# Start-up reordering: second tile's activation split moved from GpSimd to ScalarE and VectorE, first up-projection blocks of two tiles interleaved on TensorE, next input loads issued earlier

A Trainium2 kernel in raw Bass, reviewed for correctness before it was run.

## The reference

~~~python
import numpy as np
import jax
import jax.numpy as jnp
def _softmax(x, axis=-1):
    return jax.nn.softmax(x, axis=axis)
def _gelu(x):
    return jax.nn.gelu(x, approximate=True)
def _silu(x):
    return jax.nn.silu(x)
def _sigmoid(x):
    return jax.nn.sigmoid(x)
def _layernorm(x, axis=-1, eps=1e-05):
    m = jnp.mean(x, axis=axis, keepdims=True)
    v = jnp.var(x, axis=axis, keepdims=True)
    return (x - m) / jnp.sqrt(v + eps)
def _scatter_add(tgt, idx, src, axis=0):
    return tgt.at[idx].add(src)
def _segment_sum(src, seg, n):
    return jax.ops.segment_sum(src, seg, n)
kernel_name = 'mk_cond_seq_d1_seqx_r4_389f8b'
def setup_inputs(seed: int=0):
    np.random.seed(seed)
    _w = jnp.asarray
    def _rec_inputs():
        import jax
        import jax.numpy as jnp
        _rk = jax.random.key(seed)
        x = -0.0003929 + 0.9999 * jax.random.normal(jax.random.fold_in(_rk, 1), (32, 256, 256), jnp.float32)
        _lenS = 256 - jax.random.randint(jax.random.fold_in(_rk, 7), (32,), 0, max(1, 256 // 4) + 1, jnp.int32)
        _lenS2 = 256 - jax.random.randint(jax.random.fold_in(_rk, 8), (32,), 0, max(1, 256 // 4) + 1, jnp.int32)
        cond_256 = -0.0209273 + 1.04763 * jax.random.normal(jax.random.fold_in(_rk, 11), (32, 64), jnp.float32)
        return (x, cond_256)
    x, cond_256 = _rec_inputs()
    def _L0_cond_setup():
        import jax, jax.numpy as jnp
        import numpy as np
        EPS = 1e-06
        def act_quant(x):
            scale = 127.0 / jnp.clip(jnp.max(jnp.abs(x), axis=-1, keepdims=True), 1e-05, None)
            return jnp.clip(jnp.round(x * scale), -128.0, 127.0) / scale
        def weight_quant(w):
            scale = 1.0 / jnp.clip(jnp.mean(jnp.abs(w)), 1e-05, None)
            return jnp.clip(jnp.round(w * scale), -1.0, 1.0) / scale
        key = jax.random.key(seed)
        k0, k1, k2, k3, k4 = jax.random.split(key, 5)
        B, S, D, FF, C = (4, 1024, 256, 1024, 64)
        return {'x': jax.random.normal(k0, (B, S, D), jnp.float32), 'cond': jax.random.normal(k1, (B, C), jnp.float32), 'norm_w': jax.random.normal(k2, (D, C), jnp.float32) * 0.02, 'up_w': jax.random.normal(k3, (2 * FF, D), jnp.float32) * 0.02, 'down_w': jax.random.normal(k4, (D, FF), jnp.float32) * 0.02}
    _L0_cond_all = _L0_cond_setup()
    _L0_cond_in = {k: v for k, v in _L0_cond_all.items() if k in ('norm_w', 'up_w', 'down_w')}
    del _L0_cond_all
    return {'x': x, 'cond_256': cond_256, 'L0_cond_norm_w': _L0_cond_in['norm_w'], 'L0_cond_up_w': _L0_cond_in['up_w'], 'L0_cond_down_w': _L0_cond_in['down_w']}
def reference(x, cond_256, L0_cond_norm_w, L0_cond_up_w, L0_cond_down_w):
    import jax
    import jax.numpy as jnp
    def _L0_cond_ref(x, cond, norm_w, up_w, down_w):
        import jax, jax.numpy as jnp
        import numpy as np
        EPS = 1e-06
        def act_quant(x):
            scale = 127.0 / jnp.clip(jnp.max(jnp.abs(x), axis=-1, keepdims=True), 1e-05, None)
            return jnp.clip(jnp.round(x * scale), -128.0, 127.0) / scale
        def weight_quant(w):
            scale = 1.0 / jnp.clip(jnp.mean(jnp.abs(w)), 1e-05, None)
            return jnp.clip(jnp.round(w * scale), -1.0, 1.0) / scale
        scale = cond @ norm_w.T + 1.0
        ms = jnp.mean(x * x, axis=-1, keepdims=True)
        h = x * (scale[:, None, :] * jax.lax.rsqrt(ms + EPS))
        u = h @ up_w.T
        val, gate = jnp.split(u, 2, axis=-1)
        h = val * jax.nn.gelu(gate, approximate=False)
        hq = h + jax.lax.stop_gradient(act_quant(h) - h)
        wq = down_w + jax.lax.stop_gradient(weight_quant(down_w) - down_w)
        y = hq @ wq.T
        return y + x
    x = _L0_cond_ref(x, cond_256, L0_cond_norm_w, L0_cond_up_w, L0_cond_down_w)
    return x
_drawn_inputs = setup_inputs
def setup_inputs(seed=0):
    import zlib
    import numpy as np
    out = dict(_drawn_inputs(seed))
    spreads = {}
    factors = {'cond_256': 8.0, 'L0_cond_norm_w': 8.0}
    for name, (base, spread) in spreads.items():
        noise = np.random.default_rng([zlib.crc32(name.encode()), seed]).standard_normal(out[name].shape)
        drawn = base * np.exp(spread * noise) if base else spread * noise
        out[name] = jnp.asarray(drawn.astype(out[name].dtype))
    for name, factor in factors.items():
        out[name] = (out[name] * factor).astype(out[name].dtype)
    return out
~~~

## The kernel before

This version passed the check below.

~~~python
from contextlib import ExitStack
import concourse.bass as bass
from concourse import mybir
P = 128
def build(nc, x, x_t, cond_norm, up_w_t, down_w_t, out):
    fp32, fp32r, bf16, i16 = mybir.dt.float32, mybir.dt.float32r, mybir.dt.bfloat16, mybir.dt.int16
    ALU, ACT, AX = mybir.AluOpType, mybir.ActivationFunctionType, mybir.AxisListType
    B, _, _, D = x.shape
    D = x.shape[3]
    TPB = x.shape[2]
    C = cond_norm.shape[0]
    KD = D // P
    NP = up_w_t.shape[0]
    W = up_w_t.shape[4]
    FF = NP * W
    KF = FF // P
    TILES = B * TPB
    UNIT = 4
    UNITS = TILES // UNIT
    RMS_EPS = 1e-6
    CLIP = 1e-5
    ROUND = 1.5 * 2.0 ** 23
    ctx = ExitStack()
    with ctx:
        def sb(name, shape, dt):
            return ctx.enter_context(nc.sbuf_tensor(name, shape, dt))
        def ps(name, shape, dt):
            return ctx.enter_context(nc.psum_tensor(name, shape, dt))
        def sem(name):
            return ctx.enter_context(nc.semaphore(name))
        up_raw = sb("up_raw", [P, NP * 2, KD, W], fp32)
        up_hi = sb("up_hi", [P, NP * 2, KD, W], fp32r)
        up_lo = sb("up_lo", [P, NP * 2, KD, W], fp32r)
        down_raw = sb("down_raw", [P, KF, D], fp32)
        down_tmp = sb("down_tmp", [P, KF, D], fp32)
        down_t = sb("down_t", [P, KF, D], bf16)
        cond_norm_sb = sb("cond_norm_sb", [C, B + D], fp32)
        warm = sb("warm", [P, 256], bf16)
        scale_t = sb("scale_t", [P, KD, B], fp32)
        ones = sb("ones", [P, P], fp32)
        ident = sb("ident", [P, P], bf16)
        minus_half = sb("minus_half", [P, 1], fp32)
        rms_eps = sb("rms_eps", [P, 1], fp32)
        abs_sum = sb("abs_sum", [P, 1], fp32)
        mean_abs = sb("mean_abs", [P, 1], fp32)
        down_scale = sb("down_scale", [P, 1], fp32)
        x_all = sb("x_all", [P, B, TPB, D], fp32)
        xt_in = [sb(f"xt_in{i}", [P, KD, TPB, P], fp32) for i in range(2)]
        scaled = [sb(f"scaled{i}", [P, KD, P], fp32) for i in range(2)]
        a_hi = [sb(f"a_hi{i}", [P, KD, P], fp32r) for i in range(UNIT)]
        a_lo = [sb(f"a_lo{i}", [P, KD, P], fp32r) for i in range(UNIT)]
        squares = [sb(f"squares{i}", [P, D], fp32) for i in range(2)]
        mean_sq = sb("mean_sq", [P, UNIT], fp32)
        mean_sq_eps = sb("mean_sq_eps", [P, UNIT], fp32)
        rstd = sb("rstd", [P, UNIT], fp32)
        gelu = [sb(f"gelu{i}", [P, W], fp32) for i in range(NP)]
        h = [sb(f"h{i}", [P, FF], fp32) for i in range(2)]
        h_max = sb("h_max", [P, UNIT], fp32)
        last_max = sb("last_max", [P, 3], fp32)
        q_step = sb("q_step", [P, UNIT], fp32)
        q_scale = sb("q_scale", [P, UNIT], fp32)
        y_scale = sb("y_scale", [P, 2 * UNIT], fp32)
        q_rounded = [sb(f"q_rounded{i}", [P, FF], fp32) for i in range(2)]
        q = [sb(f"q{i}", [P, FF], bf16) for i in range(2)]
        q_t = [sb(f"q_t{i}", [P, KF, P], bf16) for i in range(2 * UNIT)]
        y_sb = [sb(f"y_sb{i}", [P, TPB, D], fp32) for i in range(4)]
        p_gate = [ps(f"p_gate{i}", [P, W], fp32) for i in range(NP)]
        p_val = [ps(f"p_val{i}", [P, W], fp32) for i in range(NP)]
        p_y = [ps(f"p_y{i}", [P, 512], fp32) for i in range(4)]
        scale_bank = [p_y[0], p_y[3]]
        TAIL = TILES - UNIT - 3
        p_tail = [p_y[1], p_y[2], p_y[3], p_y[0], p_gate[0], p_val[0]]
        p_last = [p_gate[1][:, :].bitcast(bf16), p_val[1][:, :].bitcast(bf16)]
        HALF = FF // 2
        LAST_AT = TILES - 2
        COLS = D // 2
        last_bank = [p_y[1], p_y[2]]
        def y_bank(u, j):
            static = isinstance(u, int) and UNIT * u + j >= TAIL
            return p_tail[UNIT * u + j - TAIL] if static else p_y[j % 2]
        up_in = [sem(f"up_in{i}") for i in range(NP * 2 * KD)]
        down_in = sem("down_in")
        cond_norm_in = sem("cond_norm_in")
        warm_ready = sem("warm_ready")
        xt_landed = [sem(f"xt_landed{i}") for i in range(2)]
        x_landed = [sem(f"x_landed{i}") for i in range(2)]
        stored = [sem(f"stored{i}") for i in range(4)]
        consts_ready = sem("consts_ready")
        ident_ready = sem("ident_ready")
        pool_step = sem("pool_step")
        dve_step = sem("dve_step")
        last_step = sem("last_step")
        last_rounded = sem("last_rounded")
        last_q = [sem(f"last_q{i}") for i in range(2)]
        last_qt = [sem(f"last_qt{i}") for i in range(2)]
        last_qt_ready = [sem(f"last_qt_ready{i}") for i in range(2)]
        scale_done = sem("scale_done")
        scale_ready = sem("scale_ready")
        up_hi_ready = sem("up_hi_ready")
        up_lo_ready = sem("up_lo_ready")
        abs_ready = sem("abs_ready")
        total_done = sem("total_done")
        ternary_step = sem("ternary_step")
        down_ready = sem("down_ready")
        y_scale_ready = sem("y_scale_ready")
        first_a_ready = sem("first_a_ready")
        a_ready = sem("a_ready")
        a_hi_ready = sem("a_hi_ready")
        squares_done = sem("squares_done")
        rstd_ready = sem("rstd_ready")
        gate_done = sem("gate_done")
        val_done = sem("val_done")
        gelu_done = sem("gelu_done")
        h_done = sem("h_done")
        q_rounded_ready = sem("q_rounded_ready")
        q_ready = sem("q_ready")
        qt_landed = [sem(f"qt_landed{i}") for i in range(2 * UNIT)]
        y_done = sem("y_done")
        y_ready = sem("y_ready")
        def slot(u, j):
            return (j + UNIT, 1) if isinstance(u, int) and u == UNITS - 1 else (j, u + 1)
        def downs_at(j, first, last):
            if first or j % TPB:
                return 0
            return TPB if not last else int(j == 0)
        def early(t, c):
            return t + TPB * c
        def y_slot(u, i):
            return i + 2 if isinstance(u, int) and u == UNITS - 1 else i
        def units(eng, body, last=None):
            body(0, True)
            with eng.Fori(1, UNITS) as u:
                body(u, False)
        block = ctx.enter_context(nc.Block())
        @block.sync
        def _(sp):
            def load_xt(u, i):
                sp.dma_start(xt_in[i][:, :, :, :].rearrange("p k j q -> p (k j q)"),
                             x_t[bass.ds(2 * u + i, 1)].rearrange("b p k j q -> p (b k j q)")).then_inc(xt_landed[i], 16)
            def load_x(u, i):
                b = 2 * u + i
                sp.dma_start(x_all[:, bass.ds(b, 1), :, :],
                             x[bass.ds(b, 1)].rearrange("b p j d -> p b j d")).then_inc(x_landed[i], 16)
            def store(u, i):
                b = 2 * u + i
                n = y_slot(u, i)
                sp.wait_ge(y_ready, UNIT * u + TPB * i + TPB)
                sp.dma_start(out[bass.ds(b, 1)].rearrange("b p j d -> p b j d"),
                             y_sb[n][:, :, :].rearrange("p (b j) d -> p b j d", b=1)).then_inc(stored[n], 16)
            tiles = sp.alloc_register("tiles")
            def transpose(u, j):
                count = UNIT * u + j + 1
                if not isinstance(u, int):
                    sp.reg_mov(tiles, count)
                    count = tiles
                sp.wait_ge(q_ready, 1)
                sp.wait_ge(q_ready, count)
                n, _ = slot(u, j)
                sp.dma_start_transpose(q_t[n][:, :, :], q[j % 2][:, :]).then_inc(qt_landed[n], 16)
            def load_up(c, k):
                sp.dma_start(up_raw[:, c, k, :], up_w_t[c // 2, c % 2, :, k, :]).then_inc(up_in[c * KD + k], 16)
            load_up(0, 0)
            load_xt(0, 0)
            load_up(0, 1)
            load_up(1, 0)
            load_up(1, 1)
            load_x(0, 0)
            for c in (2, 3):
                for k in range(KD):
                    load_up(c, k)
            load_xt(0, 1)
            sp.dma_start(down_raw[:, :, :], down_w_t).then_inc(down_in, 16)
            load_x(0, 1)
            def unit(u, first, last):
                for j in range(UNIT):
                    i = j // TPB
                    if j >= 1:
                        transpose(u, j - 1)
                    elif not first:
                        transpose(u - 1, UNIT - 1)
                    if j % TPB == 0 and not first and not last:
                        store(u - 1, i)
                    if j % TPB == TPB - 1 and not last:
                        if first and j == 1:
                            sp.wait_ge(first_a_ready, 1)
                        sp.wait_ge(a_ready, UNIT * u + j)
                        sp.wait_ge(squares_done, UNIT * u + j)
                        load_xt(u + 1, i)
                        load_x(u + 1, i)
            unit(0, True, False)
            with sp.Fori(1, UNITS - 1) as u:
                unit(u, False, False)
            unit(UNITS - 1, False, True)
            store(UNITS - 2, 0)
            store(UNITS - 2, 1)
            store(UNITS - 1, 0)
            sp.wait_ge(y_ready, TILES - 1)
            sp.dma_start(out[B - 1, :, 0, :], y_sb[3][:, 0, :]).then_inc(stored[3], 16)
            sp.wait_ge(y_ready, TILES + 1)
            sp.dma_start(out[B - 1, :, 1, COLS:D], y_sb[3][:, 1, COLS:D]).then_inc(stored[3], 16)
            for i in range(2):
                sp.wait_ge(stored[i], 16 * UNITS)
            sp.wait_ge(stored[2], 16)
            sp.wait_ge(stored[3], 16 * 3)
        @block.gpsimd
        def _(pool):
            pool.dma_start(cond_norm_sb[:, :], cond_norm).then_inc(cond_norm_in, 16)
            pool.memset(ones[:, :], 1.0).then_inc(consts_ready, 1)
            pool.memset(minus_half[:, :], -0.5).then_inc(pool_step, 1)
            pool.memset(rms_eps[:, :], RMS_EPS).then_inc(pool_step, 1)
            pool.memset(ident[:, :], 0.0).then_inc(pool_step, 1)
            pool.wait_ge(pool_step, 3)
            pool.affine_select(out=ident[:, :], in_=ident[:, :], compare_op=ALU.not_equal, fill=1.0, base=0,
                               pattern=[[-1, P]], channel_multiplier=1).then_inc(ident_ready, 1)
            pool.wait_ge(scale_ready, KD)
            BEFORE, PER_TILE = 3 + 2 + 2, 3
            def mean(t, j):
                pool.wait_ge(squares_done, t + 1)
                pool.tensor_tensor(mean_sq_eps[:, j:j + 1], mean_sq[:, j:j + 1], rms_eps[:, :],
                                   ALU.add).then_inc(pool_step, 1)
            def root(j, step):
                pool.wait_ge(pool_step, step)
                pool.tensor_tensor(rstd[:, j:j + 1], mean_sq_eps[:, j:j + 1], minus_half[:, :],
                                   ALU.pow).then_inc(rstd_ready, 1)
            def product(u, j):
                i, half = j // TPB, j % TPB
                scale = scale_t[:, :, bass.ds(2 * u + i, 1)].to_broadcast([P, KD, P])
                pool.tensor_tensor(scaled[j % 2][:, :, :], xt_in[i][:, :, half, :], scale,
                                   ALU.mult).then_inc(pool_step, 1)
                pool.tensor_tensor(a_hi[j][:, :, :], xt_in[i][:, :, half, :], scale,
                                   ALU.mult).then_inc(pool_step, 1)
            def low_part(j, step):
                pool.wait_ge(pool_step, step)
                pool.tensor_tensor(a_lo[j][:, :, :], scaled[j % 2][:, :, :], a_hi[j][:, :, :].bitcast(fp32),
                                   ALU.subtract).then_inc(a_ready, 1)
            pool.wait_ge(xt_landed[0], 16)
            product(0, 1)
            low_part(1, 5)
            mean(0, 0)
            root(0, 6)
            mean(1, 1)
            root(1, 7)
            for j in range(TPB, UNIT):
                if j % TPB == 0:
                    pool.wait_ge(xt_landed[j // TPB], 16)
                product(0, j)
                low_part(j, BEFORE + PER_TILE * (j - 2) + 2)
                mean(j, j)
                root(j, BEFORE + PER_TILE * (j - 2) + 3)
            with pool.Fori(1, UNITS) as u:
                for j in range(UNIT):
                    t = UNIT * u + j
                    step = BEFORE + PER_TILE * (t - 2)
                    if j % TPB == 0:
                        pool.wait_ge(xt_landed[j // TPB], 16 * (u + 1))
                    pool.wait_ge(val_done, NP * (t - 2))
                    mean(t, j)
                    product(u, j)
                    low_part(j, step + 3)
                    root(j, step + 3)
        @block.scalar
        def _(act):
            def square(u, j, first=False):
                if not (first and j < 2):
                    act.wait_ge(squares_done, UNIT * u + j - 1)
                i = j // TPB
                if j % TPB == 0:
                    act.wait_ge(x_landed[i], 16 * (u + 1))
                b = 2 * u + i
                act.activation(squares[j % 2][:, :], x_all[:, bass.ds(b, 1), j % TPB, :].rearrange("p b d -> p (b d)"), ACT.Square,
                               scale=D ** -0.5, accum_out=mean_sq[:, j:j + 1]).then_inc(squares_done, 1)
            def integers(u, j, first):
                t = UNIT * u + j
                act.wait_ge(q_rounded_ready, t + 1)
                if not (first and j < 2):
                    before = (u, j - 2) if j >= 2 else (u - 1, j - 2 + UNIT)
                    n, count = slot(*before)
                    act.wait_ge(qt_landed[n], 16 * count)
                act.activation(q[j % 2][:, :], q_rounded[j % 2][:, :], ACT.Copy, bias=-ROUND).then_inc(q_ready, 1)
            def high_part(c, k):
                act.wait_ge(up_in[c * KD + k], 16)
                act.activation(up_hi[:, c, k, :], up_raw[:, c, k, :], ACT.Copy).then_inc(up_hi_ready, 1)
            def early_gelu(t, c):
                n = early(t, c)
                act.wait_ge(rstd_ready, t + 1)
                act.wait_ge(gate_done, n + 1)
                if c:
                    act.wait_ge(h_done, n - 1)
                act.activation(gelu[t][:, :], p_gate[t][:, :], ACT.Gelu,
                               scale=rstd[:, t:t + 1]).then_inc(gelu_done, 1)
            act.preload_act_table(ACT.Gelu)
            for c in range(2):
                for k in range(KD):
                    high_part(c, k)
            square(0, 0, True)
            square(0, 1, True)
            high_part(2, 0)
            early_gelu(0, 0)
            high_part(2, 1)
            high_part(3, 0)
            high_part(3, 1)
            early_gelu(1, 0)
            early_gelu(0, 1)
            act.wait_ge(down_in, 16)
            act.activation(down_tmp[:, :, :], down_raw[:, :, :], ACT.Abs, accum_out=abs_sum[:, :]).then_inc(abs_ready, 1)
            square(0, 2)
            early_gelu(1, 1)
            integers(0, 0, True)
            square(0, 3)
            def unit(u, first, last=False):
                for j in range(TPB if first else 0, UNIT):
                    t = UNIT * u + j
                    act.wait_ge(rstd_ready, t + 1)
                    for c in range(NP):
                        act.wait_ge(gate_done, NP * t + c + 1)
                        act.wait_ge(h_done, NP * (t - 1) + c + 1)
                        act.activation(gelu[c][:, :], p_gate[c][:, :], ACT.Gelu,
                                       scale=rstd[:, j:j + 1]).then_inc(gelu_done, 1)
                        if c == 0 and j >= 1:
                            integers(u, j - 1, first)
                        elif c == 0:
                            integers(u - 1, UNIT - 1, False)
                    if first and j == TPB:
                        act.wait_ge(ternary_step, 4)
                        act.activation(down_t[:, :, :], down_tmp[:, :, :], ACT.Copy, bias=-ROUND).then_inc(down_ready, 1)
                    if j + 2 < UNIT:
                        square(u, j + 2)
                    elif not last:
                        square(u + 1, j + 2 - UNIT)
            unit(0, True)
            with act.Fori(1, UNITS - 1) as u:
                unit(u, False)
            unit(UNITS - 1, False, last=True)
            act.wait_ge(last_rounded, 1)
            n, count = slot(UNITS - 1, UNIT - 3)
            act.wait_ge(qt_landed[n], 16 * count)
            act.activation(q[1][:, 0:HALF], q_rounded[1][:, 0:HALF], ACT.Copy, bias=-ROUND).then_inc(last_q[0], 1)
            act.wait_ge(last_qt[0], 1)
            act.activation(q_t[-1][:, 0:KF // 2, :], p_last[0][:, 0:HALF].rearrange("p (k t) -> p k t", t=P),
                           ACT.Copy).then_inc(last_qt_ready[0], 1)
            act.wait_ge(y_ready, TILES)
            act.dma_start(out[B - 1, :, 1, 0:COLS], y_sb[3][:, 1, 0:COLS]).then_inc(stored[3], 16)
        @block.vector
        def _(dve):
            nc.vector.memset(warm[:, :], 1.0).then_inc(warm_ready, 1)
            for i in range(2):
                dve.sem_inc(stored[i], 16)
            for k in range(KD):
                dve.wait_ge(scale_done, k + 1)
                nc.vector.tensor_scalar(scale_t[:, k, :], scale_bank[k][:, 0:B], 1.0, None,
                                        ALU.add).then_inc(scale_ready, 1)
            dve.wait_ge(xt_landed[0], 16)
            for k in range(KD):
                dve.wait_ge(scale_ready, k + 1)
                nc.vector.tensor_scalar(a_hi[0][:, k, :], xt_in[0][:, k, 0, :], scale_t[:, k, 0:1], None,
                                        ALU.mult).then_inc(a_hi_ready, 1)
            dve.wait_ge(a_hi_ready, KD)
            for k in range(KD):
                last_low = nc.vector.scalar_tensor_tensor(a_lo[0][:, k, :], xt_in[0][:, k, 0, :], scale_t[:, k, 0:1],
                                                          a_hi[0][:, k, :].bitcast(fp32),
                                                          op0=ALU.mult, op1=ALU.subtract)
            last_low.then_inc(first_a_ready, 1)
            def low_part(c, k):
                dve.wait_ge(up_hi_ready, c * KD + k + 1)
                nc.vector.tensor_tensor(up_lo[:, c, k, :], up_raw[:, c, k, :], up_hi[:, c, k, :].bitcast(fp32),
                                        ALU.subtract).then_inc(up_lo_ready, 1)
            def early_h(t, c):
                n = early(t, c)
                dve.wait_ge(rstd_ready, t + 1)
                dve.wait_ge(val_done, n + 1)
                dve.wait_ge(gelu_done, n + 1)
                nc.vector.scalar_tensor_tensor(h[t][:, c * W:(c + 1) * W], p_val[t][:, :], rstd[:, t:t + 1],
                                               gelu[t][:, :], op0=ALU.mult, op1=ALU.mult).then_inc(h_done, 1)
            def ternary(stage):
                if stage == 0:
                    dve.wait_ge(total_done, 1)
                    nc.vector.tensor_scalar(mean_abs[:, :], p_y[1][:, 0:1], 1.0 / (FF * D), CLIP,
                                            ALU.mult, ALU.max).then_inc(ternary_step, 1)
                    dve.wait_ge(ternary_step, 1)
                    nc.vector.reciprocal(down_scale[:, :], mean_abs[:, :]).then_inc(ternary_step, 1)
                    dve.wait_ge(ternary_step, 2)
                    nc.vector.tensor_scalar(down_tmp[:, :, :], down_raw[:, :, :], down_scale[:, 0:1], ROUND,
                                            ALU.mult, ALU.add).then_inc(ternary_step, 1)
                if stage == 1:
                    dve.wait_ge(ternary_step, 3)
                    nc.vector.tensor_scalar(down_tmp[:, :, :], down_tmp[:, :, :], ROUND + 1.0, ROUND - 1.0,
                                            ALU.min, ALU.max).then_inc(ternary_step, 1)
            PER_TILE = 3
            def finish(u, j):
                i, half = j // TPB, j % TPB
                t = UNIT * u + j
                dve.wait_ge(y_done, t + 1)
                dve.wait_ge(y_scale_ready, t + 1)
                n, m = y_slot(u, i), slot(u, j)[0]
                if half == 0 and n == i:
                    dve.wait_ge(stored[i], 16 * (u + 1))
                nc.vector.scalar_tensor_tensor(y_sb[n][:, half, :], y_bank(u, j)[:, 0:D], y_scale[:, m:m + 1],
                                               x_all[:, bass.ds(2 * u + i, 1), half, :].rearrange("p b d -> p (b d)"),
                                               op0=ALU.mult, op1=ALU.add).then_inc(y_ready, 1)
            def last_quantised(t, s):
                j = t % UNIT
                dve.wait_ge(h_done, NP * (t + 1))
                nc.vector.tensor_reduce(last_max[:, 2:3], h[s][:, HALF:FF], axis=AX.X, op=ALU.max,
                                        apply_absolute_value=True).then_inc(last_step, 1)
                dve.wait_ge(last_step, 3)
                nc.vector.tensor_scalar(q_step[:, j:j + 1], last_max[:, 2:3], last_max[:, 1:2], 1.0 / 127.0,
                                        ALU.max, ALU.mult).then_inc(last_step, 1)
                dve.wait_ge(last_step, 4)
                nc.vector.reciprocal(q_scale[:, j:j + 1], q_step[:, j:j + 1]).then_inc(last_step, 1)
                finish(TAIL // UNIT, TAIL % UNIT)
                dve.wait_ge(q_ready, t - 1)
                dve.wait_ge(last_step, 5)
                for half, done in ((0, last_rounded), (1, last_step)):
                    cols = slice(half * HALF, (half + 1) * HALF)
                    nc.vector.tensor_scalar(q_rounded[s][:, cols], h[s][:, cols], q_scale[:, j:j + 1], ROUND,
                                            ALU.mult, ALU.add).then_inc(done, 1)
                m = slot(t // UNIT, j)[0]
                nc.vector.tensor_scalar(y_scale[:, m:m + 1], q_step[:, j:j + 1], mean_abs[:, 0:1], None,
                                        ALU.mult).then_inc(y_scale_ready, 1)
                n, count = slot(t // UNIT, j - 2)
                dve.wait_ge(qt_landed[n], 16 * count)
                dve.wait_ge(last_step, 6)
                nc.vector.tensor_scalar(q[s][:, HALF:FF], q_rounded[s][:, HALF:FF], ROUND, None,
                                        ALU.subtract).then_inc(last_q[1], 1)
            def quantised(u, j, t):
                s = j % 2
                step = PER_TILE * t
                is_early = isinstance(u, int) and u == 0 and j < TPB
                if is_early:
                    dve.wait_ge(h_done, early(j, NP - 1) + 1)
                else:
                    dve.wait_ge(h_done, NP * (t + 1))
                nc.vector.tensor_reduce(h_max[:, j:j + 1], h[s][:, :], axis=AX.X, op=ALU.max,
                                        apply_absolute_value=True).then_inc(dve_step, 1)
                dve.wait_ge(dve_step, step + 1)
                nc.vector.tensor_scalar(q_step[:, j:j + 1], h_max[:, j:j + 1], CLIP, 1.0 / 127.0,
                                        ALU.max, ALU.mult).then_inc(dve_step, 1)
                dve.wait_ge(dve_step, step + 2)
                nc.vector.reciprocal(q_scale[:, j:j + 1], q_step[:, j:j + 1]).then_inc(dve_step, 1)
                if not is_early:
                    dve.wait_ge(q_ready, t - 1)
                dve.wait_ge(dve_step, step + 3)
                nc.vector.tensor_scalar(q_rounded[s][:, :], h[s][:, :], q_scale[:, j:j + 1], ROUND,
                                        ALU.mult, ALU.add).then_inc(q_rounded_ready, 1)
            def rescale(u, j):
                m = slot(u, j)[0]
                nc.vector.tensor_scalar(y_scale[:, m:m + 1], q_step[:, j:j + 1], mean_abs[:, 0:1], None,
                                        ALU.mult).then_inc(y_scale_ready, 1)
            for c in range(2):
                for k in range(KD):
                    low_part(c, k)
            low_part(2, 0)
            early_h(0, 0)
            low_part(2, 1)
            low_part(3, 0)
            low_part(3, 1)
            early_h(1, 0)
            early_h(0, 1)
            quantised(0, 0, 0)
            early_h(1, 1)
            quantised(0, 1, 1)
            def unit(u, first, last=False):
                for j in range(TPB if first else 0, UNIT):
                    t, s = UNIT * u + j, j % 2
                    dve.wait_ge(rstd_ready, t + 1)
                    for c in range(NP):
                        dve.wait_ge(val_done, NP * t + c + 1)
                        dve.wait_ge(gelu_done, NP * t + c + 1)
                        nc.vector.scalar_tensor_tensor(h[s][:, c * W:(c + 1) * W], p_val[c][:, :],
                                                       rstd[:, j:j + 1], gelu[c][:, :],
                                                       op0=ALU.mult, op1=ALU.mult).then_inc(h_done, 1)
                        if first and j == TPB:
                            ternary(c)
                        if first and j == TPB and c == 0:
                            for done in range(TPB):
                                rescale(0, done)
                        if last and j == UNIT - 1 and c == 0:
                            dve.wait_ge(h_done, NP * t + 1)
                            nc.vector.tensor_reduce(last_max[:, 0:1], h[s][:, 0:HALF], axis=AX.X, op=ALU.max,
                                                    apply_absolute_value=True).then_inc(last_step, 1)
                            dve.wait_ge(last_step, 1)
                            nc.vector.tensor_scalar(last_max[:, 1:2], last_max[:, 0:1], CLIP, None,
                                                    ALU.max).then_inc(last_step, 1)
                        if downs_at(j, first, last) > c:
                            finish(u - 1, j + c)
                    if last and j == UNIT - 1:
                        last_quantised(t, s)
                        break
                    quantised(u, j, t)
                    rescale(u, j)
            unit(0, True)
            with dve.Fori(1, UNITS - 1) as u:
                unit(u, False)
            unit(UNITS - 1, False, last=True)
            for t in range(TAIL + 1, TILES - 1):
                finish(t // UNIT, t % UNIT)
                if t == TAIL + 2:
                    dve.wait_ge(last_qt[1], 1)
                    nc.vector.tensor_copy(q_t[-1][:, KF // 2:KF, :],
                                          p_last[1][:, 0:HALF].rearrange("p (k t) -> p k t", t=P)
                                          ).then_inc(last_qt_ready[1], 1)
            dve.wait_ge(y_scale_ready, TILES)
            for half in range(2):
                dve.wait_ge(y_done, TILES + half)
                cols = slice(half * COLS, (half + 1) * COLS)
                nc.vector.scalar_tensor_tensor(y_sb[3][:, 1, cols], last_bank[half][:, 0:COLS], y_scale[:, 7:8],
                                               x_all[:, B - 1, 1, cols], op0=ALU.mult,
                                               op1=ALU.add).then_inc(y_ready, 1)
        @block.tensor
        def _(pe):
            def keep_busy(times):
                for _ in range(times):
                    nc.tensor.matmul(p_y[2][:, 0:256], warm[:, 0:P], warm[:, :], start=True, stop=True)
            pe.wait_ge(warm_ready, 1)
            keep_busy(10)
            pe.wait_ge(cond_norm_in, 16)
            for k in range(KD):
                nc.tensor.matmul(scale_bank[k][:, 0:B], cond_norm_sb[:, B + k * P:B + (k + 1) * P],
                                 cond_norm_sb[:, 0:B], start=True, stop=True).then_inc(scale_done, 1)
            keep_busy(4)
            def early_up(t, c):
                n = early(t, c)
                if t == 1 and c == 0:
                    pe.wait_ge(a_ready, 1)
                for which, bank, done, read in ((0, p_gate[t], gate_done, gelu_done), (1, p_val[t], val_done, h_done)):
                    col = 2 * c + which
                    if c:
                        pe.wait_ge(read, n - 1)
                    for k in range(KD):
                        if t == 0 and c == 0 and which == 0:
                            pe.wait_ge(a_hi_ready, k + 1)
                        if t == 0:
                            pe.wait_ge(up_hi_ready, col * KD + k + 1)
                        nc.tensor.matmul(bank[:, :], a_hi[t][:, k, :], up_hi[:, col, k, :], start=(k == 0), stop=False)
                        if t == 0 and n == 0 and which == 0 and k == 0:
                            pe.wait_ge(first_a_ready, 1)
                        nc.tensor.matmul(bank[:, :], a_lo[t][:, k, :], up_hi[:, col, k, :], start=False, stop=False)
                    for k in range(KD):
                        if t == 0:
                            pe.wait_ge(up_lo_ready, col * KD + k + 1)
                        last = nc.tensor.matmul(bank[:, :], a_hi[t][:, k, :], up_lo[:, col, k, :],
                                                start=False, stop=(k == KD - 1))
                    last.then_inc(done, 1)
            def up(u, j, c):
                t = UNIT * u + j
                if c == 0:
                    pe.wait_ge(a_ready, t)
                for which, bank, done, read in ((0, p_gate[c], gate_done, gelu_done), (1, p_val[c], val_done, h_done)):
                    col = 2 * c + which
                    pe.wait_ge(read, NP * (t - 1) + c + 1)
                    products = [(a_lo[j], up_hi), (a_hi[j], up_lo), (a_hi[j], up_hi)]
                    for n, (a, w) in enumerate(products):
                        for k in range(KD):
                            last = nc.tensor.matmul(bank[:, :], a[:, k, :], w[:, col, k, :],
                                                    start=(n == 0 and k == 0),
                                                    stop=(n == len(products) - 1 and k == KD - 1))
                    last.then_inc(done, 1)
            def down(u, j):
                t = UNIT * u + j
                n, count = slot(u, j)
                pe.wait_ge(qt_landed[n], 16 * count)
                bank = y_bank(u, j)
                if bank in p_gate:
                    pe.wait_ge(gelu_done, NP * (TILES - 1) + p_gate.index(bank) + 1)
                elif bank in p_val:
                    pe.wait_ge(h_done, NP * (TILES - 1) + p_val.index(bank) + 1)
                elif isinstance(u, int) and t >= TAIL and bank is p_y[0]:
                    pe.wait_ge(y_ready, TAIL)
                for k in range(KF):
                    last = nc.tensor.matmul(bank[:, 0:D], q_t[n][:, k, :], down_t[:, k, :],
                                            start=(k == 0), stop=(k == KF - 1))
                last.then_inc(y_done, 1)
            def last_down():
                for half in range(2):
                    pe.wait_ge(y_ready, TAIL + 1 + half)
                    for k in range(KF):
                        if half == 0 and k % (KF // 2) == 0:
                            pe.wait_ge(last_qt_ready[k // (KF // 2)], 1)
                        last = nc.tensor.matmul(last_bank[half][:, 0:COLS], q_t[-1][:, k, :],
                                                down_t[:, k, half * COLS:(half + 1) * COLS],
                                                start=(k == 0), stop=(k == KF - 1))
                    last.then_inc(y_done, 1)
            def unit(u, first, last=False):
                for j in range(TPB if first else 0, UNIT):
                    up(u, j, 0)
                    for n in range(downs_at(j, first, last)):
                        down(u - 1, j + n)
                    if first and j == TPB:
                        pe.wait_ge(consts_ready, 1)
                        pe.wait_ge(abs_ready, 1)
                        nc.tensor.matmul(p_y[1][:, 0:1], ones[:, :], abs_sum[:, :], start=True,
                                         stop=True).then_inc(total_done, 1)
                    up(u, j, 1)
            for c in range(NP):
                for t in range(TPB):
                    early_up(t, c)
            unit(0, True)
            pe.wait_ge(down_ready, 1)
            with pe.Fori(1, UNITS - 1) as u:
                unit(u, False)
            unit(UNITS - 1, False, last=True)
            for t in range(TAIL, TILES):
                if t == LAST_AT:
                    pe.wait_ge(ident_ready, 1)
                    for half in range(2):
                        pe.wait_ge(last_q[half], 1)
                        for k in range(KF // 2):
                            col = half * HALF + k * P
                            last = nc.tensor.transpose(p_last[half][:, k * P:(k + 1) * P], q[1][:, col:col + P],
                                                       ident[:, :])
                        last.then_inc(last_qt[half], 1)
                if t < TILES - 1:
                    down(t // UNIT, t % UNIT)
            last_down()
def kernel(x, cond_256, L0_cond_norm_w, L0_cond_up_w, L0_cond_down_w):
    import numpy as np
    import concourse.bacc as bacc
    from concourse.bass_utils import run_bass_kernel_spmd
    B, S, D = x.shape
    KD, TPB = D // P, S // P
    FF = L0_cond_down_w.shape[1]
    W = 512
    tokens = np.ascontiguousarray(x).reshape(B, P, TPB, D)
    laid = {
        "x": tokens,
        "x_t": np.ascontiguousarray(tokens.reshape(B, P, TPB, KD, P).transpose(0, 4, 3, 2, 1)),
        "cond_norm": np.ascontiguousarray(np.concatenate([np.asarray(cond_256).T, np.asarray(L0_cond_norm_w).T], axis=1)),
        "up_w_t": np.ascontiguousarray(
            np.asarray(L0_cond_up_w).reshape(2, FF // W, W, KD, P)[::-1].transpose(1, 0, 4, 3, 2)),
        "down_w_t": np.ascontiguousarray(np.asarray(L0_cond_down_w).reshape(D, FF // P, P).transpose(2, 1, 0)),
    }
    nc = bacc.Bacc("TRN2", target_bir_lowering=False, num_devices=1)
    args = [nc.dram_tensor(name, a.shape, mybir.dt.from_np(a.dtype), kind="ExternalInput").ap()
            for name, a in laid.items()]
    out = nc.dram_tensor("out", (B, P, TPB, D), mybir.dt.float32, kind="ExternalOutput").ap()
    build(nc, *args, out)
    r = run_bass_kernel_spmd(nc, [laid], core_ids=[0])
    return r.results[0]["out"].reshape(B, S, D)
~~~

## The change

The change shortens the kernel's start. ScalarE now makes the high part of tile 1 and VectorE its low part, so GpSimd's slower products leave the critical path. TensorE runs the first up-projection blocks of tiles 0 and 1 together, using each weight piece as it becomes ready. The small conditioning load moves to ScalarE's DMA queue, and the loads of the third batch row go out as soon as `xt_in[0]` has been consumed.

~~~diff
--- before.py
+++ after.py
@@ -105,8 +105,9 @@
         y_scale_ready = sem("y_scale_ready")
         first_a_ready = sem("first_a_ready")
         a_ready = sem("a_ready")
         a_hi_ready = sem("a_hi_ready")
+        second_a_hi_ready = sem("second_a_hi_ready")
         squares_done = sem("squares_done")
         rstd_ready = sem("rstd_ready")
         gate_done = sem("gate_done")
         val_done = sem("val_done")
@@ -170,8 +171,11 @@
                     load_up(c, k)
             load_xt(0, 1)
             sp.dma_start(down_raw[:, :, :], down_w_t).then_inc(down_in, 16)
             load_x(0, 1)
+            sp.wait_ge(first_a_ready, TPB)
+            load_xt(1, 0)
+            load_x(1, 0)
             def unit(u, first, last):
                 for j in range(UNIT):
                     i = j // TPB
                     if j >= 1:
@@ -179,12 +183,10 @@
                     elif not first:
                         transpose(u - 1, UNIT - 1)
                     if j % TPB == 0 and not first and not last:
                         store(u - 1, i)
-                    if j % TPB == TPB - 1 and not last:
-                        if first and j == 1:
-                            sp.wait_ge(first_a_ready, 1)
-                        sp.wait_ge(a_ready, UNIT * u + j)
+                    if j % TPB == TPB - 1 and not last and not (first and j == 1):
+                        sp.wait_ge(a_ready, UNIT * u + j - 1)
                         sp.wait_ge(squares_done, UNIT * u + j)
                         load_xt(u + 1, i)
                         load_x(u + 1, i)
             unit(0, True, False)
@@ -203,18 +205,17 @@
             sp.wait_ge(stored[2], 16)
             sp.wait_ge(stored[3], 16 * 3)
         @block.gpsimd
         def _(pool):
-            pool.dma_start(cond_norm_sb[:, :], cond_norm).then_inc(cond_norm_in, 16)
             pool.memset(ones[:, :], 1.0).then_inc(consts_ready, 1)
             pool.memset(minus_half[:, :], -0.5).then_inc(pool_step, 1)
             pool.memset(rms_eps[:, :], RMS_EPS).then_inc(pool_step, 1)
             pool.memset(ident[:, :], 0.0).then_inc(pool_step, 1)
             pool.wait_ge(pool_step, 3)
             pool.affine_select(out=ident[:, :], in_=ident[:, :], compare_op=ALU.not_equal, fill=1.0, base=0,
                                pattern=[[-1, P]], channel_multiplier=1).then_inc(ident_ready, 1)
             pool.wait_ge(scale_ready, KD)
-            BEFORE, PER_TILE = 3 + 2 + 2, 3
+            BEFORE, PER_TILE = 3 + 2, 3
             def mean(t, j):
                 pool.wait_ge(squares_done, t + 1)
                 pool.tensor_tensor(mean_sq_eps[:, j:j + 1], mean_sq[:, j:j + 1], rms_eps[:, :],
                                    ALU.add).then_inc(pool_step, 1)
@@ -232,15 +233,12 @@
             def low_part(j, step):
                 pool.wait_ge(pool_step, step)
                 pool.tensor_tensor(a_lo[j][:, :, :], scaled[j % 2][:, :, :], a_hi[j][:, :, :].bitcast(fp32),
                                    ALU.subtract).then_inc(a_ready, 1)
-            pool.wait_ge(xt_landed[0], 16)
-            product(0, 1)
-            low_part(1, 5)
             mean(0, 0)
-            root(0, 6)
+            root(0, 4)
             mean(1, 1)
-            root(1, 7)
+            root(1, 5)
             for j in range(TPB, UNIT):
                 if j % TPB == 0:
                     pool.wait_ge(xt_landed[j // TPB], 16)
                 product(0, j)
@@ -287,12 +285,19 @@
                 if c:
                     act.wait_ge(h_done, n - 1)
                 act.activation(gelu[t][:, :], p_gate[t][:, :], ACT.Gelu,
                                scale=rstd[:, t:t + 1]).then_inc(gelu_done, 1)
+            act.dma_start(cond_norm_sb[:, :], cond_norm).then_inc(cond_norm_in, 16)
             act.preload_act_table(ACT.Gelu)
-            for c in range(2):
-                for k in range(KD):
-                    high_part(c, k)
+            high_part(0, 0)
+            act.wait_ge(xt_landed[0], 16)
+            for k in range(KD):
+                act.wait_ge(scale_ready, k + 1)
+                act.activation(a_hi[1][:, k, :], xt_in[0][:, k, 1, :], ACT.Copy,
+                               scale=scale_t[:, k, 0:1]).then_inc(second_a_hi_ready, 1)
+            high_part(0, 1)
+            for k in range(KD):
+                high_part(1, k)
             square(0, 0, True)
             square(0, 1, True)
             high_part(2, 0)
             early_gelu(0, 0)
@@ -353,14 +358,14 @@
             for k in range(KD):
                 dve.wait_ge(scale_ready, k + 1)
                 nc.vector.tensor_scalar(a_hi[0][:, k, :], xt_in[0][:, k, 0, :], scale_t[:, k, 0:1], None,
                                         ALU.mult).then_inc(a_hi_ready, 1)
-            dve.wait_ge(a_hi_ready, KD)
-            for k in range(KD):
-                last_low = nc.vector.scalar_tensor_tensor(a_lo[0][:, k, :], xt_in[0][:, k, 0, :], scale_t[:, k, 0:1],
-                                                          a_hi[0][:, k, :].bitcast(fp32),
+            def x_low_part(t):
+                for k in range(KD):
+                    last = nc.vector.scalar_tensor_tensor(a_lo[t][:, k, :], xt_in[0][:, k, t, :], scale_t[:, k, 0:1],
+                                                          a_hi[t][:, k, :].bitcast(fp32),
                                                           op0=ALU.mult, op1=ALU.subtract)
-            last_low.then_inc(first_a_ready, 1)
+                last.then_inc(first_a_ready, 1)
             def low_part(c, k):
                 dve.wait_ge(up_hi_ready, c * KD + k + 1)
                 nc.vector.tensor_tensor(up_lo[:, c, k, :], up_raw[:, c, k, :], up_hi[:, c, k, :].bitcast(fp32),
                                         ALU.subtract).then_inc(up_lo_ready, 1)
@@ -445,11 +450,16 @@
             def rescale(u, j):
                 m = slot(u, j)[0]
                 nc.vector.tensor_scalar(y_scale[:, m:m + 1], q_step[:, j:j + 1], mean_abs[:, 0:1], None,
                                         ALU.mult).then_inc(y_scale_ready, 1)
-            for c in range(2):
-                for k in range(KD):
-                    low_part(c, k)
+            dve.wait_ge(a_hi_ready, KD)
+            x_low_part(0)
+            low_part(0, 0)
+            dve.wait_ge(second_a_hi_ready, KD)
+            x_low_part(1)
+            low_part(0, 1)
+            for k in range(KD):
+                low_part(1, k)
             low_part(2, 0)
             early_h(0, 0)
             low_part(2, 1)
             low_part(3, 0)
@@ -511,30 +521,45 @@
             def keep_busy(times):
                 for _ in range(times):
                     nc.tensor.matmul(p_y[2][:, 0:256], warm[:, 0:P], warm[:, :], start=True, stop=True)
             pe.wait_ge(warm_ready, 1)
-            keep_busy(10)
+            keep_busy(13)
             pe.wait_ge(cond_norm_in, 16)
             for k in range(KD):
                 nc.tensor.matmul(scale_bank[k][:, 0:B], cond_norm_sb[:, B + k * P:B + (k + 1) * P],
                                  cond_norm_sb[:, 0:B], start=True, stop=True).then_inc(scale_done, 1)
-            keep_busy(4)
-            def early_up(t, c):
-                n = early(t, c)
-                if t == 1 and c == 0:
-                    pe.wait_ge(a_ready, 1)
+            keep_busy(2)
+            def first_blocks():
+                for which, banks, done in ((0, p_gate, gate_done), (1, p_val, val_done)):
+                    for k in range(KD):
+                        piece = which * KD + k + 1
+                        hi, lo = up_hi[:, which, k, :], up_lo[:, which, k, :]
+                        pe.wait_ge(up_hi_ready, piece)
+                        pe.wait_ge(a_hi_ready, k + 1)
+                        nc.tensor.matmul(banks[0][:, :], a_hi[0][:, k, :], hi, start=(k == 0), stop=False)
+                        pe.wait_ge(second_a_hi_ready, k + 1)
+                        nc.tensor.matmul(banks[1][:, :], a_hi[1][:, k, :], hi, start=(k == 0), stop=False)
+                        pe.wait_ge(first_a_ready, 1)
+                        nc.tensor.matmul(banks[0][:, :], a_lo[0][:, k, :], hi, start=False, stop=False)
+                        if piece > 1:
+                            nc.tensor.matmul(banks[1][:, :], a_lo[1][:, k, :], hi, start=False, stop=False)
+                        pe.wait_ge(up_lo_ready, piece)
+                        last = [nc.tensor.matmul(banks[t][:, :], a_hi[t][:, k, :], lo, start=False, stop=(k == KD - 1))
+                                for t in range(TPB)]
+                        if piece == 1:
+                            pe.wait_ge(first_a_ready, TPB)
+                            nc.tensor.matmul(banks[1][:, :], a_lo[1][:, k, :], hi, start=False, stop=False)
+                    for t in range(TPB):
+                        last[t].then_inc(done, 1)
+            def second_block(t):
+                n = early(t, 1)
                 for which, bank, done, read in ((0, p_gate[t], gate_done, gelu_done), (1, p_val[t], val_done, h_done)):
-                    col = 2 * c + which
-                    if c:
-                        pe.wait_ge(read, n - 1)
+                    col = 2 + which
+                    pe.wait_ge(read, n - 1)
                     for k in range(KD):
-                        if t == 0 and c == 0 and which == 0:
-                            pe.wait_ge(a_hi_ready, k + 1)
                         if t == 0:
                             pe.wait_ge(up_hi_ready, col * KD + k + 1)
                         nc.tensor.matmul(bank[:, :], a_hi[t][:, k, :], up_hi[:, col, k, :], start=(k == 0), stop=False)
-                        if t == 0 and n == 0 and which == 0 and k == 0:
-                            pe.wait_ge(first_a_ready, 1)
                         nc.tensor.matmul(bank[:, :], a_lo[t][:, k, :], up_hi[:, col, k, :], start=False, stop=False)
                     for k in range(KD):
                         if t == 0:
                             pe.wait_ge(up_lo_ready, col * KD + k + 1)
@@ -543,9 +568,9 @@
                     last.then_inc(done, 1)
             def up(u, j, c):
                 t = UNIT * u + j
                 if c == 0:
-                    pe.wait_ge(a_ready, t)
+                    pe.wait_ge(a_ready, t - 1)
                 for which, bank, done, read in ((0, p_gate[c], gate_done, gelu_done), (1, p_val[c], val_done, h_done)):
                     col = 2 * c + which
                     pe.wait_ge(read, NP * (t - 1) + c + 1)
                     products = [(a_lo[j], up_hi), (a_hi[j], up_lo), (a_hi[j], up_hi)]
@@ -590,11 +615,11 @@
                         pe.wait_ge(abs_ready, 1)
                         nc.tensor.matmul(p_y[1][:, 0:1], ones[:, :], abs_sum[:, :], start=True,
                                          stop=True).then_inc(total_done, 1)
                     up(u, j, 1)
-            for c in range(NP):
-                for t in range(TPB):
-                    early_up(t, c)
+            first_blocks()
+            for t in range(TPB):
+                second_block(t)
             unit(0, True)
             pe.wait_ge(down_ready, 1)
             with pe.Fori(1, UNITS - 1) as u:
                 unit(u, False)
~~~

## The check

The check is the build for the chip, then a run in the instruction-level simulator with its race detector on. The run must end, and the outputs must be finite and agree with the reference within bounds. The ways it can end:

A. it passes
B. a data race: two accesses to the same memory (SBUF, PSUM or DRAM) that nothing orders, a PSUM bank conflict among them
C. a semaphore race: a wait that different increments can meet, or an increment or clear that is not ordered with a wait and can change what the wait sees
D. deadlock or hang: instructions wait on each other for ever, whether the build finds the cycle, the simulator stops, or the run times out
E. NaN or inf turns up in an output or on the way
F. wrong values: finite, but they differ from the reference by more than the check allows
G. a read of memory that was never written or still holds another tile's data, or an access out of bounds
H. the build refuses the kernel: no space, an operand or instruction that the hardware rules do not allow, or a check of the builder such as low-precision accumulation
I. the chip stops the program with an error

## The review, before the run

**Early loads on SP (highest risk).** SP now runs `sp.wait_ge(first_a_ready, TPB)`, then `load_xt(1, 0)` and `load_x(1, 0)`.

- `xt_in[0]` is safe. Its readers are the VectorE `a_hi[0]` and `a_lo` operations and the two ScalarE `a_hi[1]` activations. VectorE waits `second_a_hi_ready >= KD` before `x_low_part(1)`, whose last instruction raises `first_a_ready` to 2. Both waits on `xt_landed[0] >= 16` precede that point, and GpSimd's old wait at 16 is gone. Its loop waits for 32 at u=1.
- The bytes of `x_all` are safe. `load_x(1, 0)` fills row b=2, while the first squares read row 0.
- `x_landed[0]` is not safe. `load_x(0, 0)` and `load_x(1, 0)` each add 16 to it. The consumer of the first is `square(0, 0, True)`, through `act.wait_ge(x_landed[i], 16 * (u + 1))`, which is 16.
  - On ScalarE that wait comes after the `a_hi[1]` activations, `high_part(0, 1)` and both `high_part(1, k)`.
  - SP's release depends only on the `a_hi[1]` activations and VectorE work. It implies neither that `load_x(0, 0)` has landed nor that `square(0, 0)` has passed its wait.
  - Two DMAs can therefore be outstanding on one semaphore while a wait for 16 is pending. The increments of `load_x(1, 0)` can help meet it.

The old code closed this with `sp.wait_ge(squares_done, UNIT * u + j)`. At u=0, j=1 that is `squares_done >= 1`, so `square(0, 0)` had already consumed the first 16. The new condition `not (first and j == 1)` drops it for this load. Since `x_all` has a separate row for each b, ordering the semaphore is the useful job of that wait.

Issuing both loads from SP does not repair it. The Trainium skill ("DMA: Bandwidth & Descriptors") says completion is not FIFO per issuing engine, and that two in-flight DMAs sharing a semaphore can satisfy a wait before the earlier one lands. Likely timing favours `load_x(0, 0)`, so values could still be right, but a happens-before detector should object. The separate `up_in` semaphores follow the safe discipline.

**Later loads.** At u=0, j=3, SP waits `a_ready >= 2` and `squares_done >= 3`. At u=1, j=1, it waits 4 and 5. Both cover the tile being replaced and the matching x wait.

**GpSimd counts.** Three memsets plus two means give `BEFORE = 5`; roots wait 4 and 5. Tile 2 reaches 7 after its products and 8 after its mean; tile 3 reaches 10 and 11. Loop tile 4 starts at 11, and both its waits are 14. These are consistent.

**`a_ready`.** Tile t now gives t-1. `pe.wait_ge(a_ready, t - 1)` and SP's `UNIT * u + j - 1` match.

**TensorE.** Each tile and bank receives three products per k. The postponed piece-1 `a_lo[1]` matmul is issued before k=1 and before the stop. `start` occurs once per bank. The `last[t]` increments produce done counts 1 and 2, matching `early(t, 0)`; second blocks give 3 and 4. All `a_lo[1]` reads follow `first_a_ready >= TPB`.

**Reuse of `a_hi[1]` and `a_lo[1]`.** At t=5 GpSimd waits `val_done >= 6`; tile 1 finishes at 4. Safe.

**Deadlock.** VectorE's `low_part(0, 0)` needs only ScalarE's first high part. ScalarE's `a_hi[1]` needs `scale_ready`, which follows the conditioning load and TensorE. No cycle was found.

**Numerics and operands.** The residual is taken against the actual `a_hi[1]`, so ScalarE rounding is compensated. A Copy with a `[P,1]` scale and fp32r output has an ordinary shape. Extra warm-up matmuls use only `p_y[2]`.

The least trusted place is `load_x(1, 0)` against the first wait on `x_landed[0]`.

A 17%, B 5%, C 72%, D 2%, E 0.5%, F 1%, G 1%, H 1%, I 0.5%.

Forecast: C.

## The result

The version failed with a semaphore race.

~~~text
SemaphoreRace: SP (I-67) increments semaphore 113:x_landed0 from 16 to 32 and is not ordered after Activation (I-349)'s wait for it >= 16, which can be met by SP (I-57) (incremented it to 16) and also by this update: on hardware the wait may pass after either.
~~~

## The repair

A later version passed the same check. Against the failing version:

~~~diff
--- before.py
+++ after.py
@@ -174,6 +174,7 @@
             load_x(0, 1)
             sp.wait_ge(first_a_ready, TPB)
             load_xt(1, 0)
+            sp.wait_ge(squares_done, TPB)
             load_x(1, 0)
             def unit(u, first, last):
                 for j in range(UNIT):
~~~

## Why

The fault lies in the early loads on SP. After `sp.wait_ge(first_a_ready, TPB)` the new code issues `load_xt(1, 0)` and `load_x(1, 0)`. Both `load_x(0, 0)` and `load_x(1, 0)` add 16 to `x_landed[0]`.

The message's names can be counted out. From `load_x(0, 0)` SP issues four `load_up` transfers, `load_xt(0, 1)`, the `down_raw` load, `load_x(0, 1)`, one wait, `load_xt(1, 0)` and then `load_x(1, 0)`. That is ten steps, the distance from I-57 to I-67. So I-57 is the load of row 0 and I-67 the load of row 2. The only wait for 16 on this semaphore is in `square(0, 0, True)`, from `act.wait_ge(x_landed[i], 16 * (u + 1))`, and it is I-349.

Nothing orders I-67 after I-349:

1. SP is released when `first_a_ready` is 2, which the last instruction of `x_low_part(1)` on VectorE raises.
2. VectorE needs `second_a_hi_ready >= KD`, which the two ScalarE activations for `a_hi[1]` raise.
3. On ScalarE those activations come before `high_part(0, 1)`, the two `high_part(1, k)` and only then `square(0, 0, True)`.

SP can therefore issue I-67 while ScalarE has yet to reach or pass its wait. Increments from either load can then meet that wait.

The version before had `sp.wait_ge(squares_done, UNIT * u + j)` ahead of the same loads. At u=0, j=1 that asks for 1, and `square(0, 0)` can raise it only after passing its wait. The clause `not (first and j == 1)` removed the pair of loads from that place, and the wait did not move with them.

The repair adds `sp.wait_ge(squares_done, TPB)` before `load_x(1, 0)`. A value of 2 needs both first squares to finish, so the wait for 16 has been passed before I-67 is issued. This is a cure: the second load's increments cannot exist while the first wait is pending. A threshold of 1, as in the version before, should order the same pair, since `square(0, 0)` raises `squares_done` to 1 only after its wait for 16; at this place it is not run. The new wait adds no cycle, because the two squares and the ScalarE instructions before them depend on no load that SP issues after it.

`load_xt(1, 0)` stays ahead of the new wait, and the repaired version passed. Its semaphore is ordered by `first_a_ready`: VectorE waits for `xt_landed[0]` at 16 before `x_low_part`, ScalarE waits for it before `a_hi[1]`, and GpSimd's first wait on it now asks for 32.

The buffer `x_all` is not at fault: rows 0 and 2 are separate. The GpSimd step counts, the `a_ready` thresholds, the interleaved matmuls, the warm-up counts and the moved `cond_norm` load are untouched by the repair and have nothing to do with the message.

The evidence does not settle whether the failing version's values would have been right, since the report is about ordering.

## On a chip

It could do harm: the Trainium skill's page "DMA: Bandwidth & Descriptors" records stale partitions on trn2 when two DMAs in flight shared a semaphore, since the later one's engine completions fill the count. Here `square(0, 0)` could then read part of row 0 of `x_all` before it lands. Nothing shown says how often; the load of row 0 is issued ten SP instructions earlier, so it would need a slow engine far behind the others.

## The review in hindsight

The review was right on letter, semaphore and pair of loads. The deciding step was to separate the bytes from the count: it found that `x_all` rows do not overlap, yet asked whether the wait for 16 had been passed before the second 16 could arrive.

It then traced what SP's release implies: "SP's release depends only on the `a_hi[1]` activations and VectorE work." It set this against ScalarE's program order, where the square comes later. It also named the removed `squares_done` condition as the line that had held the order, and the repair restores a wait on that semaphore at that load. It correctly told `xt_landed[0]`, whose waits at 16 precede the release, from `x_landed[0]`, whose wait does not; the repair leaves `load_xt(1, 0)` early. No real flaw shows.

## What to carry to other kernels

When a load is moved earlier, check two things separately: that its destination is free, and, where an earlier load on its semaphore may still be in flight, that every wait for the earlier count has been passed before the load is issued. A wait that looks needless for the data may be the only thing that orders the semaphore. Where a wait counts the first of two DMAs on one semaphore and not the second, they need an order, for example through the consumer or through the issuing engine's own wait for the first, or a semaphore each, even when both are issued from one engine.
